# Feed-forward weights held resident for the last two chunks in SBUF that the scan has finished with, plus the buffer order and weight-ring bookkeeping this needs

A Trainium2 kernel in raw Bass, reviewed for correctness before it was run.

## The reference

~~~python
import numpy as np
import jax
import jax.numpy as jnp
def _softmax(x, axis=-1):
    return jax.nn.softmax(x, axis=axis)
def _gelu(x):
    return jax.nn.gelu(x, approximate=True)
def _silu(x):
    return jax.nn.silu(x)
def _sigmoid(x):
    return jax.nn.sigmoid(x)
def _layernorm(x, axis=-1, eps=1e-05):
    m = jnp.mean(x, axis=axis, keepdims=True)
    v = jnp.var(x, axis=axis, keepdims=True)
    return (x - m) / jnp.sqrt(v + eps)
def _scatter_add(tgt, idx, src, axis=0):
    return tgt.at[idx].add(src)
def _segment_sum(src, seg, n):
    return jax.ops.segment_sum(src, seg, n)
kernel_name = 'mk_sandwich_d1_jaxref_r4_856e08'
def setup_inputs(seed: int=0):
    np.random.seed(seed)
    _w = jnp.asarray
    def _L0_attn_setup():
        import jax, jax.numpy as jnp
        import numpy as np
        B_, L_, D_MODEL, D_INNER, N_, DT_RANK, K_ = (2, 512, 512, 1024, 16, 128, 4)
        def _causal_depthwise_conv(x, w, b):
            K = w.shape[0]
            L = x.shape[1]
            padded = jnp.pad(x, ((0, 0), (K - 1, 0), (0, 0)))
            out = sum((w[k] * padded[:, k:k + L, :] for k in range(K)))
            return out + b
        def _selective_scan(x, delta, Bm, Cm, A):
            b, L, d = x.shape
            n = A.shape[1]
            def step(h, inp):
                dt_t, B_t, C_t, x_t = inp
                dA = jnp.exp(dt_t[..., None] * A)
                h = dA * h + (dt_t * x_t)[..., None] * B_t[:, None, :]
                y = jnp.einsum('bdn,bn->bd', h, C_t)
                return (h, y)
            xs = (delta.transpose(1, 0, 2), Bm.transpose(1, 0, 2), Cm.transpose(1, 0, 2), x.transpose(1, 0, 2))
            h0 = jnp.zeros((b, d, n), x.dtype)
            _, ys = jax.lax.scan(step, h0, xs)
            return ys.transpose(1, 0, 2)
        key = jax.random.key(seed)
        ks = jax.random.split(key, 12)
        sc = lambda fan_in: 1.0 / np.sqrt(fan_in)
        hidden_states = jax.random.normal(ks[0], (B_, L_, D_MODEL), dtype=jnp.float32)
        W_in = jax.random.normal(ks[1], (D_MODEL, 2 * D_INNER), jnp.float32) * sc(D_MODEL)
        b_in = jnp.zeros((2 * D_INNER,), jnp.float32)
        conv_w = jax.random.normal(ks[2], (K_, D_INNER), jnp.float32) * (1.0 / np.sqrt(K_ * D_INNER))
        conv_b = jnp.zeros((D_INNER,), jnp.float32)
        W_x = jax.random.normal(ks[3], (D_INNER, DT_RANK + 2 * N_), jnp.float32) * sc(D_INNER)
        W_dt = jax.random.normal(ks[4], (DT_RANK, D_INNER), jnp.float32) * sc(DT_RANK)
        b_dt = jnp.zeros((D_INNER,), jnp.float32)
        W_out = jax.random.normal(ks[5], (D_INNER, D_MODEL), jnp.float32) * sc(D_INNER)
        b_out = jnp.zeros((D_MODEL,), jnp.float32)
        a_log = jnp.log(jnp.tile(jnp.arange(1, N_ + 1, dtype=jnp.float32)[None, :], (D_INNER, 1)))
        d_param = jnp.ones((D_INNER,), jnp.float32)
        return {'hidden_states': hidden_states, 'W_in': W_in, 'b_in': b_in, 'conv_w': conv_w, 'conv_b': conv_b, 'W_x': W_x, 'W_dt': W_dt, 'b_dt': b_dt, 'W_out': W_out, 'b_out': b_out, 'a_log': a_log, 'd_param': d_param}
    _L0_attn_in = _L0_attn_setup()
    def _L0_ffn_setup():
        import jax, jax.numpy as jnp
        import numpy as np
        HIDDEN = 512
        INTER = 2048
        SCALE = 64.0
        def fwht(x):
            orig_shape = x.shape
            n = orig_shape[-1]
            x = x.reshape(-1, n)
            h = 1
            while h < n:
                x = x.reshape(-1, n // (2 * h), 2, h)
                a, b = (x[:, :, 0, :], x[:, :, 1, :])
                x = jnp.stack([a + b, a - b], axis=2).reshape(-1, n)
                h *= 2
            return (x / jnp.sqrt(jnp.asarray(n, x.dtype))).reshape(orig_shape)
        key = jax.random.key(seed)
        ks = jax.random.split(key, 8)
        inp = jax.random.normal(ks[0], (4, 512, HIDDEN), dtype=jnp.float32)
        SU_ug = jnp.where(jax.random.bernoulli(ks[1], 0.5, (HIDDEN,)), 1.0, -1.0).astype(jnp.float32)
        SU_dp = jnp.where(jax.random.bernoulli(ks[2], 0.5, (INTER,)), 1.0, -1.0).astype(jnp.float32)
        Wscale_ug = jax.random.uniform(ks[3], (2 * INTER,), jnp.float32, 0.5, 1.5)
        Wscale_dp = jax.random.uniform(ks[4], (HIDDEN,), jnp.float32, 0.5, 1.5)
        W_up = jax.random.normal(ks[5], (INTER, HIDDEN), dtype=jnp.float32) * 0.02
        W_gate = jax.random.normal(ks[6], (INTER, HIDDEN), dtype=jnp.float32) * 0.02
        W_down = jax.random.normal(ks[7], (HIDDEN, INTER), dtype=jnp.float32) * 0.02
        return {'input': inp, 'SU_ug': SU_ug, 'SU_dp': SU_dp, 'Wscale_ug': Wscale_ug, 'Wscale_dp': Wscale_dp, 'W_up': W_up, 'W_gate': W_gate, 'W_down': W_down}
    _L0_ffn_in = _L0_ffn_setup()
    _d = {'L0_attn_hidden_states': _L0_attn_in['hidden_states'], 'L0_attn_W_in': _L0_attn_in['W_in'], 'L0_attn_b_in': _L0_attn_in['b_in'], 'L0_attn_conv_w': _L0_attn_in['conv_w'], 'L0_attn_conv_b': _L0_attn_in['conv_b'], 'L0_attn_W_x': _L0_attn_in['W_x'], 'L0_attn_W_dt': _L0_attn_in['W_dt'], 'L0_attn_b_dt': _L0_attn_in['b_dt'], 'L0_attn_W_out': _L0_attn_in['W_out'], 'L0_attn_b_out': _L0_attn_in['b_out'], 'L0_attn_a_log': _L0_attn_in['a_log'], 'L0_attn_d_param': _L0_attn_in['d_param'], 'L0_ffn_SU_ug': _L0_ffn_in['SU_ug'], 'L0_ffn_SU_dp': _L0_ffn_in['SU_dp'], 'L0_ffn_Wscale_ug': _L0_ffn_in['Wscale_ug'], 'L0_ffn_Wscale_dp': _L0_ffn_in['Wscale_dp'], 'L0_ffn_W_up': _L0_ffn_in['W_up'], 'L0_ffn_W_gate': _L0_ffn_in['W_gate'], 'L0_ffn_W_down': _L0_ffn_in['W_down']}
    _x0 = _d['L0_attn_hidden_states']
    _d['L0_attn_hidden_states'] = jax.random.normal(jax.random.fold_in(jax.random.key(seed), 1), (4, 1024, 512), dtype=_x0.dtype)
    del _x0
    return _d
def reference(L0_attn_hidden_states, L0_attn_W_in, L0_attn_b_in, L0_attn_conv_w, L0_attn_conv_b, L0_attn_W_x, L0_attn_W_dt, L0_attn_b_dt, L0_attn_W_out, L0_attn_b_out, L0_attn_a_log, L0_attn_d_param, L0_ffn_SU_ug, L0_ffn_SU_dp, L0_ffn_Wscale_ug, L0_ffn_Wscale_dp, L0_ffn_W_up, L0_ffn_W_gate, L0_ffn_W_down):
    def _L0_attn_ref(hidden_states, W_in, b_in, conv_w, conv_b, W_x, W_dt, b_dt, W_out, b_out, a_log, d_param):
        import jax, jax.numpy as jnp
        import numpy as np
        B_, L_, D_MODEL, D_INNER, N_, DT_RANK, K_ = (2, 512, 512, 1024, 16, 128, 4)
        def _causal_depthwise_conv(x, w, b):
            K = w.shape[0]
            L = x.shape[1]
            padded = jnp.pad(x, ((0, 0), (K - 1, 0), (0, 0)))
            out = sum((w[k] * padded[:, k:k + L, :] for k in range(K)))
            return out + b
        def _selective_scan(x, delta, Bm, Cm, A):
            b, L, d = x.shape
            n = A.shape[1]
            def step(h, inp):
                dt_t, B_t, C_t, x_t = inp
                dA = jnp.exp(dt_t[..., None] * A)
                h = dA * h + (dt_t * x_t)[..., None] * B_t[:, None, :]
                y = jnp.einsum('bdn,bn->bd', h, C_t)
                return (h, y)
            xs = (delta.transpose(1, 0, 2), Bm.transpose(1, 0, 2), Cm.transpose(1, 0, 2), x.transpose(1, 0, 2))
            h0 = jnp.zeros((b, d, n), x.dtype)
            _, ys = jax.lax.scan(step, h0, xs)
            return ys.transpose(1, 0, 2)
        proj = hidden_states @ W_in + b_in
        hidden, gate = jnp.split(proj, 2, axis=-1)
        conv_out = jax.nn.silu(_causal_depthwise_conv(hidden, conv_w, conv_b))
        xproj = conv_out @ W_x
        dt_in, Bm, Cm = jnp.split(xproj, [DT_RANK, DT_RANK + N_], axis=-1)
        delta = jax.nn.softplus(dt_in @ W_dt + b_dt)
        A = -jnp.exp(a_log)
        y = _selective_scan(conv_out, delta, Bm, Cm, A)
        y = y + conv_out * d_param
        y = y * jax.nn.silu(gate)
        return y @ W_out + b_out
    def _L0_ffn_ref(input, SU_ug, SU_dp, Wscale_ug, Wscale_dp, W_up, W_gate, W_down):
        import jax, jax.numpy as jnp
        import numpy as np
        HIDDEN = 512
        INTER = 2048
        SCALE = 64.0
        def fwht(x):
            orig_shape = x.shape
            n = orig_shape[-1]
            x = x.reshape(-1, n)
            h = 1
            while h < n:
                x = x.reshape(-1, n // (2 * h), 2, h)
                a, b = (x[:, :, 0, :], x[:, :, 1, :])
                x = jnp.stack([a + b, a - b], axis=2).reshape(-1, n)
                h *= 2
            return (x / jnp.sqrt(jnp.asarray(n, x.dtype))).reshape(orig_shape)
        n = SU_ug.shape[0]
        x = input.reshape(-1, n)
        x = fwht(x * SU_ug) / SCALE
        x_up = x @ W_up.T * (Wscale_ug[:INTER] * SCALE)
        x_gate = x @ W_gate.T * (Wscale_ug[INTER:] * SCALE)
        x = jax.nn.silu(x_gate) * x_up
        x = fwht(x * SU_dp) / SCALE
        x = x @ W_down.T * (Wscale_dp * SCALE)
        return x.reshape(input.shape)
    x = L0_attn_hidden_states
    x = x + _layernorm(_L0_attn_ref(_layernorm(x, axis=-1), L0_attn_W_in, L0_attn_b_in, L0_attn_conv_w, L0_attn_conv_b, L0_attn_W_x, L0_attn_W_dt, L0_attn_b_dt, L0_attn_W_out, L0_attn_b_out, L0_attn_a_log, L0_attn_d_param), axis=-1)
    x = x + _layernorm(_L0_ffn_ref(_layernorm(x, axis=-1), L0_ffn_SU_ug, L0_ffn_SU_dp, L0_ffn_Wscale_ug, L0_ffn_Wscale_dp, L0_ffn_W_up, L0_ffn_W_gate, L0_ffn_W_down), axis=-1)
    return x
_drawn_inputs = setup_inputs
def setup_inputs(seed=0):
    import zlib
    import numpy as np
    out = dict(_drawn_inputs(seed))
    spreads = {'L0_attn_b_in': (0.0, 0.1),
     'L0_attn_conv_b': (0.0, 0.1),
     'L0_attn_b_dt': (0.0, 0.8),
     'L0_attn_b_out': (0.0, 0.1),
     'L0_attn_d_param': (1.0, 0.2)}
    factors = {'L0_attn_W_x': 8.0, 'L0_attn_W_dt': 8.0, 'L0_attn_a_log': 8.0}
    for name, (base, spread) in spreads.items():
        noise = np.random.default_rng([zlib.crc32(name.encode()), seed]).standard_normal(out[name].shape)
        drawn = base * np.exp(spread * noise) if base else spread * noise
        out[name] = jnp.asarray(drawn.astype(out[name].dtype))
    for name, factor in factors.items():
        out[name] = (out[name] * factor).astype(out[name].dtype)
    return out
~~~

## The kernel before

This version passed the check below.

Parts that the change does not touch are left out, as marked.

~~~python
import concourse.bass as bass
from concourse import mybir
from contextlib import ExitStack
F32 = mybir.dt.float32
F32R = mybir.dt.float32r
ALU = mybir.AluOpType
ACT = mybir.ActivationFunctionType
P = 128
DM, DI, NST, DTR, KC = 512, 1024, 16, 128, 4
FF = 2048
BATCH, SEQ = 4, 1024
TOK = BATCH * SEQ
EPS = 1e-5
BIG = 3.0e38
T = 256
TB = T // P
NCH = TOK // T
CPB = SEQ // T
KT = DM // P
DT = DI // P
HALO = KC - 1
def wait_first(eng, sem, value, passed):
    eng.wait_ge(sem, value)
    eng.sem_inc(passed, 1)
HT = FF // P
def fused_block(nc, x, W, scratch_bc, scratch_ug, scratch_wd, out):
    TILES = 16
    with ExitStack() as once:
        def first(name, shape, dt=F32):
            return once.enter_context(nc.sbuf_tensor(name, shape, dt))
        w_down = first("had_down", [P, TILES, DM])
        had_in0 = first("had_in0", [P, KT, DM])
        wscale = first("had_wscale", [P, 1, DM])
        h128 = [first(f"h128_{s}", [P, P]) for s in ("plus", "minus")]
        split = {"y_lo": first("had_y_lo", [P, KT, DM], F32R), "y_hi": first("had_y_hi", [P, KT, DM], F32R),
                 "x_hi": first("had_x_hi", [P, KT, DM], F32R), "x_lo": first("had_x_lo", [P, KT, DM], F32R)}
        pong = first("had_pong", [P, TILES, DM])
    with ExitStack() as once:
        split["r_hi"] = first("had_r_hi", [P, KT, DM], F32R)
        split["r_lo"] = first("had_r_lo", [P, KT, DM], F32R)
        had_in1 = first("had_in1", [P, KT, DM])
        had_in2 = first("had_in2", [P, KT, DM])
    had_in = (had_in0, had_in1, had_in2)
    ctx = ExitStack()
    with ctx:
        def sb(name, shape, dt=F32):
            return ctx.enter_context(nc.sbuf_tensor(name, shape, dt))
        def pb(name, shape):
            return ctx.enter_context(nc.psum_tensor(name, shape, F32))
        def sem(name):
            return ctx.enter_context(nc.semaphore(name))
        wug = [sb(f"wug{i}", [P, 4, KT, P], F32R) for i in range(2)]
        wd = [sb(f"wd{i}", [P, 2, DM], F32R) for i in range(2)]
        fxT = [sb(f"fxT_{s}", [P, KT, T], F32R) for s in ("hi", "lo")]
        fo = sb("fo", [P, TB, DM])
        th = sb("th", [P, T])
        prod = [sb(f"prod{i}", [P, T]) for i in range(2)]
        prod_hi = [sb(f"prod_hi{i}", [P, T], F32R) for i in range(2)]
        prod_lo = [sb(f"prod_lo{i}", [P, T], F32R) for i in range(2)]
        xr = [sb(f"xr{i}", [P, TB, DM]) for i in range(2)]
        acc = {1: sb("acc1", [P, TB, DI])}
        w_out = sb("w_out", [P, DT, DM])
        h = [sb(f"h{i}", [P, DT, T]) for i in range(2)]
        acc[0] = sb("acc0", [P, TB, DI])
        gate = sb("gate", [P, DT, T])
        w_x = sb("w_x", [P, DT, DTR + 2 * NST])
        w_dt = sb("w_dt", [P, DI])
        RING = 4
        w_in = [sb(f"w_in{i}", [P, KT, P]) for i in range(RING)]
        taps = sb("taps", [P, DT, KC])
        ident = sb("ident", [P, P])
        b_in = sb("b_in", [P, 2 * DT])
        b_conv = sb("b_conv", [P, DT])
        b_dt = sb("b_dt", [P, DT])
        d_skip = sb("d_skip", [P, DT])
        b_out = sb("b_out", [P, DM])
        a_neg = sb("a_neg", [P, DT, NST])
        half = sb("half", [P, TB])
        half_gate = sb("half_gate", [P, 2 * HT])
        su_ug = sb("su_ug", [P, KT])
        su_dp = sb("su_dp", [P, HT])
        gate_up = sb("gate_up", [P, HT])
        row_scale = sb("row_scale", [P, HT])
        xb = sb("xb", [P, TB, DM])
        ob = sb("ob", [P, TB, DM])
        NORMS = ("x", "o", "f", "z")
        stats, mv, veps, rstd, mrs, shift = ({w: sb(f"{name}_{w}", [P, TB] + ([k] if k else [])) for w in NORMS}
                                             for name, k in (("stats", 6), ("mv", 2), ("veps", 0), ("rstd", 0), ("mrs", 0), ("shift", 0)))
        xnT = [sb(f"xnT{i}", [P, KT, T]) for i in range(2)]
        hid = sb("hid", [P, DT, HALO + T])
        tap = [sb(f"tap{i}", [P, HALO, T]) for i in range(2)]
        conv = [sb(f"conv{i}", [P, DT, T]) for i in range(2)]
        delta = [sb(f"delta{i}", [P, DT, T]) for i in range(2)]
        u = sb("u", [P, DT, T])
        dt_rows = sb("dt_rows", [P, TB, DTR])
        dtin = sb("dtin", [P, T])
        bc = sb("bc", [TB * 2 * NST, P])
        bcT = [sb(f"bcT{i}", [P, TB, 2 * NST]) for i in range(2)]
        NBG = 2
        NG = NST // NBG
        bb = [sb(f"bb{i}", [P, NBG, T]) for i in range(2)]
        dbx = [sb(f"dbx{i}", [P, DT, T]) for i in range(2)]
        carry = sb("carry", [P, NST, DT])
        da0 = sb("da0", [P, NST, DT])
        NQ, DQ = 4, DT // 4
        hT = pb("hT", [P, DI])
        da = [pb(f"decay{i}", [P, DQ, T]) for i in range(2)]
        pM = pb("pM", [P, 2, T])
        pF = pb("pF", [P, 2, T])
        pD = [pb(f"pD{i}", [P, DM]) for i in range(TB)]
        loaded = sem("loaded"); loaded_late = sem("loaded_late"); setup_d = sem("setup_d"); setup_p = sem("setup_p"); setup_a = sem("setup_a")
        x_in = sem("x_in"); res_in = [sem("res_in0"), sem("res_in1")]; out_stored = [sem("out_stored0"), sem("out_stored1")]
        w_piece = [sem(f"w_piece{i}") for i in range(RING)]
        ug_in = [sem("ug_in0"), sem("ug_in1")]; wd_in = [sem("wd_in0"), sem("wd_in1")]
        stats_done, mv_done, veps_done, rstd_done, mrs_done, shift_done = (
            {w: sem(f"{name}_{w}_done") for w in NORMS} for name in ("stats", "mv", "veps", "rstd", "mrs", "shift"))
        xn_done = sem("xn_done"); fn_done = sem("fn_done"); on_done = sem("on_done"); zn_done = sem("zn_done")
        z_evac = sem("z_evac"); x2_done = sem("x2_done"); z_added = sem("z_added")
        da_zeroed = sem("da_zeroed"); halo_done = sem("halo_done")
        m_filled = sem("m_filled"); m_evac = sem("m_evac")
        tap_done = sem("tap_done"); tap_added = sem("tap_added"); conv_done = sem("conv_done"); gate_done = sem("gate_done")
        bc_stored = sem("bc_stored")
        bb_in = [sem("bb_in0"), sem("bb_in1")]
        delta_done = sem("delta_done"); u_done = sem("u_done")
        da_done = sem("da_done"); da0_raw = sem("da0_raw"); da0_done = sem("da0_done"); inject_done = sem("inject_done")
        prod_done = sem("prod_done"); dbx_done = sem("dbx_done"); half_done = sem("half_done"); scan_done = sem("scan_done")
        carry_done = sem("carry_done"); h_turned = sem("h_turned"); acc_done = sem("acc_done")
        x_turned = sem("x_turned"); xT_evac = sem("xT_evac"); fx_turned = sem("fx_turned"); fx_hi = sem("fx_hi"); fx_lo = sem("fx_lo")
        y_turned = sem("y_turned"); y_skip = sem("y_skip"); y_gated = sem("y_gated"); out_mm = sem("out_mm")
        ug_mm = sem("ug_mm"); tanh_done = sem("tanh_done"); silu_done = sem("silu_done"); p_done = sem("p_done")
        p_hi = sem("p_hi"); p_lo = sem("p_lo"); down_mm = sem("down_mm")
        NLOAD, NLATE = 11, 3
        w_out_in = sem("w_out_in"); down_in = [sem("down_in0"), sem("down_in1")]; wscale_in = sem("wscale_in")
        had_loaded = [sem(f"had_loaded{i}") for i in range(len(had_in))]
        had_setup = sem("had_setup"); first_tap = sem("first_tap"); turned_dve = sem("turned_dve"); turned_pool = sem("turned_pool")
        had_mm = sem("had_mm"); had_hi = sem("had_hi"); had_lo = sem("had_lo")
        had_stored = {name: sem(f"had_stored_{name}") for name in split}
        sp_passed, dve_passed, pool_passed = (sem(f"{e}_passed") for e in ("sp", "dve", "pool"))
        SLOTS = 2 * NST
        LAST = NCH + 2
        SPARE = (NCH - 2) * HT
        def chunk(c):
            return c if 0 <= c < NCH else None
        M_AFTER_FRONT = [("hid", i) for i in range(4)]
        M_DELTA = [("rows", 0), ("turn", 0)] + [("dt", i) for i in range(4)]
        M_SEQ = [(kind, 0, i) for kind, i in M_AFTER_FRONT + M_DELTA]
        T_SEQ = [("x", 0, 0)]
        PIECES = [("hid", 0, dt) for dt in range(DT)]
# ... lines 149 to 161 left out
            if cur is not None:
                M_SEQ += [("gate", cur, i) for i in range(2)]
                PIECES += [("gate", cur, dt) for dt in range(DT)]
                T_SEQ += [("h", cur, 0)]
            if back is not None:
                T_SEQ += [("y", back, 1)]
            if front is not None:
                M_SEQ += [(kind, front, i) for kind, i in M_DELTA]
            if cur is not None:
                M_SEQ += [("gate", cur, i) for i in range(2, 4)]
                T_SEQ += [("h", cur, i) for i in range(1, TB * (NST - 1))]
        M_NO = {use: i for i, use in enumerate(M_SEQ)}
        T_NO = {use: i for i, use in enumerate(T_SEQ)}
        PIECE_NO = {use: i for i, use in enumerate(PIECES)}
        def gate_up_bank(no):
            return da[0] if no >= SPARE and no % 2 else pF
        def bank_users(no):
            return no - 1 if no > SPARE else no
        def saves(c):
            return (c + 1) % CPB != 0
        def restarts(c):
            return c % CPB == 0
        def save_no(c, n):
            return NST * sum(saves(i) for i in range(c)) + n + 1
        def inject_no(c, part):
            return 2 * sum(not restarts(i) for i in range(c)) + part + 1
        def prod_no(c, i):
            return (NST + 1) * sum(not restarts(j) for j in range(c)) + i + 1
        PE_HID = {0: (0, range(0, 2)), 1: (0, range(2, 8)), 2: (1, range(0, 2)), 3: (1, range(2, 8)),
                  4: (2, range(0, 2)), 5: (2, range(2, 8)), 6: (3, range(0, 2)), 7: (3, range(2, 8))}
        PE_OUT = {8: range(0, 1), 9: range(1, 4), 10: range(4, 5), 11: range(5, 8), 12: range(8, 9), 13: range(9, 12),
                  14: range(12, 13), 15: range(13, 16)}
        PE_GATE = {16: (0, range(0, 2)), 17: (0, range(2, 8)), 18: (1, range(0, 2)), 19: (1, range(2, 8)),
                   28: (2, range(0, 2)), 29: (2, range(2, 8)), 30: (3, range(0, 2)), 31: (3, range(2, 8))}
        PE_XPROJ = {20: range(0, 4), 21: range(4, 12), 22: range(12, 16)}
        PE_DT = {24: 0, 25: 1, 26: 2, 27: 3}
        UG_SLOT = {2 + 2 * ft: ft for ft in range(HT - 1)}
        DOWN_SLOT = {7 + 2 * ft: ft for ft in range(HT - 3)}
        DOWN_LATE = {3: HT - 2, 5: HT - 1}
        ACT_HID = {2: 0, 4: 1, 6: 2, 8: 3}
        ACT_TAPS = {8: 0, 9: 1, 10: 2, 12: 3, 13: 4, 14: 5, 15: 6, 16: 7}
        DVE_OUT = {12: 0, 16: 1}
        ACT_GATE = {18: 0, 20: 1, 30: 2}
        ACT_DT = {25: 0, 26: 1, 27: 2, 28: 3}
        POOL_ADDS = {5: (0,), 6: (1, 2), 7: (3, 4), 8: (5, 6), 9: (7,)}
        GROUPS = [("up", 0)] + [("down", q) for q in range(KT)] + [("up", q) for q in range(1, KT)] + [("gate", q) for q in range(KT)]
        NTILE = KT * len(GROUPS)
        UG_GROUPS = [g for g, (name, q) in enumerate(GROUPS) if name != "down"]
        SETS = ["x" if g % 2 == 0 else "y" for g in range(8)] + ["r"] * (len(GROUPS) - 8)
# ... lines 211 to 213 left out
        IN_BUF = dict(zip(UG_GROUPS, (0, 0, 1, 2, 0, 1, 2, 0)))
# ... lines 215 to 227 left out
        HAD_PE, HAD_EVAC, HAD_STORE, HAD_LOAD = ({(c, k): [] for c in range(2) for k in range(SLOTS)} for i in range(4))
# ... lines 229 to 247 left out
        DVE_COLS = 352
# ... lines 249 to 254 left out
        def butterfly(eng, i, stride, cols, done, count):
# ... lines 256 to 261 left out
            eng.tensor_tensor(d1, s0, s1, ALU.subtract).then_inc(done, 1)
        block = ctx.enter_context(nc.Block())
        def run(front0, slot):
            front0()
            for c in range(LAST + 1):
                for k in range(SLOTS):
                    slot(c, k, chunk(c), chunk(c + 1), chunk(c - 1), chunk(c - 2), chunk(c - 3))
        def rows_of(t, j):
            return t[j, :, :].rearrange("(a p) m -> p a m", p=P)
        @block.sync
        def _(sp):
            def load_pieces(kind, j, pair):
                no = PIECE_NO[kind, j, 2 * pair]
                if no >= RING:
                    old = PIECES[no - RING]
                    wait_first(sp, m_filled, M_NO[old[0], old[1], old[2] // 2] + 1, sp_passed)
                for a in range(2):
                    unit = 2 * pair + a + (DT if kind == "gate" else 0)
                    sp.dma_start(w_in[(no + a) % RING][:, :, :], W["W_in"][unit, :, :, :]).then_inc(w_piece[(no + a) % RING], 16)
            def load_x(j):
                if j:
                    wait_first(sp, x_turned, j, sp_passed)
                sp.dma_start(xb[:, :, :], rows_of(x, j)).then_inc(x_in, 16)
            def load_ug(j, ft):
                no = j * HT + ft
                if no >= 2:
                    wait_first(sp, ug_mm, no - 1, sp_passed)
                if no == 0:
                    for part in ("r_hi", "r_lo"):
                        wait_first(sp, had_stored[part], 16 * SETS.count("r"), sp_passed)
                sp.dma_start(wug[no % 2][:, :, :, :].bitcast(F32), scratch_ug[ft, :, :, :].rearrange("p s (k m) -> p s k m", k=KT)).then_inc(ug_in[no % 2], 16)
            def load_wd(j, ft):
                no = j * HT + ft
                if no >= 2:
                    wait_first(sp, down_mm, no - 1, sp_passed)
                if no == 0:
                    wait_first(sp, had_mm, NTILE, sp_passed)
                sp.dma_start(wd[no % 2][:, :, :].bitcast(F32), scratch_wd[ft, :, :, :]).then_inc(wd_in[no % 2], 16)
            def store_bc(j):
                wait_first(sp, m_evac, M_NO["turn", j, 0] + 1, sp_passed)
                for tb in range(TB):
                    sp.dma_start(scratch_bc[j:j + 1, :, tb * P:(tb + 1) * P].rearrange("a n t -> (a n) t"),
                                 bc[2 * NST * tb:2 * NST * (tb + 1), :]).then_inc(bc_stored, 16)
            def b_rows(j, g):
                if g < 2:
                    wait_first(sp, bc_stored, 16 * TB * (j + 1), sp_passed)
                if NG * j + g >= 2:
                    wait_first(sp, dbx_done, j * NST + NBG * (g - 1), sp_passed)
                sp.dma_start(bb[g % 2][:, :, :],
                             scratch_bc[j:j + 1, NBG * g:NBG * (g + 1), :].broadcast_to([P, NBG, T])).then_inc(bb_in[g % 2], 16)
            def load_res(j):
                if j >= 2:
                    wait_first(sp, out_stored[j % 2], 16 * (j // 2), sp_passed)
                if j == 0:
                    wait_first(sp, had_stored["y_lo"], 16 * SETS.count("y"), sp_passed)
                sp.dma_start(xr[j % 2][:, :, :], rows_of(x, j)).then_inc(res_in[j % 2], 16)
            def store_out(j):
                wait_first(sp, z_added, j + 1, sp_passed)
                sp.dma_start(rows_of(out, j), xr[j % 2][:, :, :]).then_inc(out_stored[j % 2], 16)
            def load_had(g):
                name, q = GROUPS[g]
                older = [i for i in UG_GROUPS if i < g and IN_BUF[i] == IN_BUF[g]]
                if older or IN_BUF[g]:
                    wait_first(sp, had_mm, KT * ((older[-1] if older else KT) + 1), sp_passed)
                sp.dma_start(had_in[IN_BUF[g]][:, :, :], W[f"W_{name}"].rearrange("(k p) f -> p k f", p=P)[:, :, DM * q:DM * (q + 1)]
                             ).then_inc(had_loaded[IN_BUF[g]], 16)
            def store_had(g):
                name, q = GROUPS[g]
                for s, (part, done) in enumerate((("hi", had_hi), ("lo", had_lo))):
                    wait_first(sp, done, KT * (g + 1), sp_passed)
                    place = f"{SETS[g]}_{part}"
                    if name == "down":
                        dst = scratch_wd[KT * q:KT * (q + 1), :, s, :]
                    else:
                        dst = scratch_ug[KT * q:KT * (q + 1), :, 2 * (name == "gate") + s, :]
                    sp.dma_start(dst.rearrange("a p m -> p a m"), split[place][:, :, :].bitcast(F32)).then_inc(had_stored[place], 16)
            def load_down(i):
                tiles = slice(TILES // 2 * i, TILES // 2 * (i + 1))
                sp.dma_start(w_down[:, tiles, :], W["W_down"].rearrange("(k p) m -> p k m", p=P)[:, tiles, :]).then_inc(down_in[i], 16)
            def load_out():
                for part in ("x_hi", "x_lo"):
                    wait_first(sp, had_stored[part], 16 * SETS.count("x"), sp_passed)
                sp.dma_start(w_out[:, :, :], W["W_out"].rearrange("(k p) n -> p k n", p=P)).then_inc(w_out_in, 16)
            def front0():
# ... lines 346 to 410 left out
            for j in (NCH - 2, NCH - 1):
                sp.wait_ge(out_stored[j % 2], 16 * (NCH // 2))
        @block.tensor
        def _(pe):
# ... lines 415 to 433 left out
            def turn_x(j):
                pe.wait_ge(xn_done, TB * (j + 1))
                begin_t(("x", j, 0))
                for kt in range(KT):
                    for tb in range(TB):
                        mm = pe.transpose(hT[:, kt * T + tb * P:kt * T + (tb + 1) * P], xb[:, tb, kt * P:(kt + 1) * P], ident[:, :])
                mm.then_inc(x_turned, 1)
            def turn_f(j):
                pe.wait_ge(fn_done, TB * (j + 1))
                begin_t(("f", j, 0))
                for kt in range(KT):
                    for tb in range(TB):
                        mm = pe.transpose(hT[:, kt * T + tb * P:kt * T + (tb + 1) * P], ob[:, tb, kt * P:(kt + 1) * P], ident[:, :])
                mm.then_inc(fx_turned, 1)
            def turn_y(j, i):
                if i == 0:
                    pe.wait_ge(acc_done, NST * TB * (j + 1))
                begin_t(("y", j, i))
                for a in range(DT // 2):
                    dt = DT // 2 * i + a
                    for tb in range(TB):
                        mm = pe.transpose(hT[:, a * T + tb * P:a * T + (tb + 1) * P], acc[j % 2][:, tb, dt * P:(dt + 1) * P], ident[:, :])
                mm.then_inc(y_turned, 1)
            def turn_h(j, n, tb):
                if tb == 0:
                    pe.wait_ge(scan_done, NQ * (NST * j + n + 1))
                begin_t(("h", j, TB * n + tb))
                for dt in range(DT):
                    mm = pe.transpose(hT[:, dt * P:(dt + 1) * P], h[n % 2][:, dt, tb * P:(tb + 1) * P], ident[:, :])
                mm.then_inc(h_turned, 1)
            def in_proj(kind, j, pair, steps):
                for i in steps:
# ... lines 466 to 474 left out
                    if i == 2 * KT - 1:
                        mm.then_inc(m_filled, 1)
            def x_proj(j, steps):
                for i in steps:
# ... lines 479 to 484 left out
                    if i == TB * DT - 1:
                        mm.then_inc(m_filled, 1)
            def turn_rows(j):
                begin_m(("turn", j, 0))
                pe.transpose(pM[0:TB * 2 * NST, 1, 0:P], bcT[j % 2][:, :, :].rearrange("p a n -> p (a n)"), ident[:, :])
                for tb in range(TB):
                    mm = pe.transpose(pM[:, 0, tb * P:(tb + 1) * P], dt_rows[:, tb, :], ident[:, :])
                mm.then_inc(m_filled, 1)
            def dt_proj(j, pair):
                begin_m(("dt", j, pair))
                for a in range(2):
                    dt = 2 * pair + a
                    mm = pe.matmul(pM[:, a, :], w_dt[:, dt * P:(dt + 1) * P], dtin[:, :], start=True, stop=True)
                mm.then_inc(m_filled, 1)
            def out_proj(j, steps):
                for i in steps:
                    tb, dt = divmod(i, DT)
                    if dt == 0:
                        begin_m(("out", j, tb))
                    if i == 0:
                        pe.wait_ge(y_gated, j + 1)
                        if j == 0:
                            pe.wait_ge(w_out_in, 16)
                    o = pM[:, :, :].rearrange("p a t -> p (a t)")
                    mm = pe.matmul(o, gate[:, dt, tb * P:(tb + 1) * P], w_out[:, dt, :], start=(dt == 0), stop=(dt == DT - 1))
                    if dt == DT - 1:
                        mm.then_inc(m_filled, 1)
            PASSES = ((0, 0), (0, 1), (1, 0))
            def up_gate(j, ft):
                no = j * HT + ft
                pe.wait_ge(ug_in[no % 2], 16 * (no // 2 + 1))
                if ft == 0:
                    pe.wait_ge(fx_lo, 2 * (j + 1))
                if no:
                    pe.wait_ge(p_done, bank_users(no))
                else:
                    pe.wait_ge(had_lo, NTILE)
                if no == SPARE + 1:
                    pe.wait_ge(scan_done, NQ * NST * NCH)
                for which in (1, 0):
                    for kt in range(KT):
                        for i, (a, b) in enumerate(PASSES):
                            mm = pe.matmul(gate_up_bank(no)[:, which, :], wug[no % 2][:, 2 * which + a, kt, :], fxT[b][:, kt, :],
                                           start=(kt == 0 and i == 0), stop=(kt == KT - 1 and i == len(PASSES) - 1))
                mm.then_inc(ug_mm, 1)
            def down(j, ft):
                no = j * HT + ft
                pe.wait_ge(wd_in[no % 2], 16 * (no // 2 + 1))
                pe.wait_ge(p_lo, no + 1)
                if ft == 0 and j:
                    pe.wait_ge(z_evac, TB * j)
                split = (prod_hi[no % 2], prod_lo[no % 2])
                for tb in range(TB):
                    for i, (a, b) in enumerate(PASSES):
                        mm = pe.matmul(pD[tb][:, :], split[a][:, tb * P:(tb + 1) * P], wd[no % 2][:, b, :],
                                       start=(ft == 0 and i == 0), stop=(ft == HT - 1 and i == len(PASSES) - 1))
                mm.then_inc(down_mm, 1)
            def had(o, i):
                g, r = divmod(o, KT)
                if i == 0:
                    if o == 0:
                        pe.wait_ge(had_setup, 5)
                    if o == KT:
                        pe.wait_ge(turned_dve, 16)
                        pe.wait_ge(turned_pool, 16)
                    if o >= len(had_bank):
                        pe.wait_ge(had_lo, o - len(had_bank) + 1)
                    if g in UG_GROUPS and r == 0:
                        pe.wait_ge(had_loaded[IN_BUF[g]], 16 * (in_use(g) + 1))
                if g in UG_GROUPS:
                    src, last, minus = had_in[IN_BUF[g]][:, i, :], i == KT - 1, (r & i).bit_count() % 2
                else:
                    src, last, minus = w_down[:, KT * GROUPS[g][1] + r, :], True, 0
                mm = pe.matmul(had_bank[o % len(had_bank)], h128[minus][:, :], src, start=(i == 0), stop=last)
                if last:
                    mm.then_inc(had_mm, 1)
            def slot(c, k, cur, front, back, ff, fold):
                in_slot(c, k, cur, front, back, ff, fold)
                for o, i in HAD_PE.get((c, k), ()):
                    had(o, i)
            def in_slot(c, k, cur, front, back, ff, fold):
                n, tb = divmod(k, 2)
                if k == 0:
                    if front is not None:
# ... lines 569 to 639 left out
        def _(act):
# ... lines 641 to 660 left out
            def f_hi(j):
# ... lines 662 to 664 left out
                if j:
                    act.wait_ge(ug_mm, HT * j)
                for i in range(2):
                    act.activation(fxT[0][:, 2 * i:2 * i + 2, :].rearrange("p k t -> p (k t)"), hT[:, i * DM:(i + 1) * DM],
# ... lines 669 to 677 left out
            def conv_taps(j, dt):
                if dt == 0 and j >= 2:
                    act.wait_ge(y_gated, j - 1)
                act.wait_ge(m_evac, M_NO["hid", j, dt // 2] + 1)
                if DT * j + dt >= 2:
# ... lines 683 to 688 left out
            def conv_silu(j):
                act.wait_ge(tap_added, HALO * DT * (j + 1))
                act.activation(conv[j % 2][:, :, :], conv[j % 2][:, :, :], ACT.Silu).then_inc(conv_done, 1)
            def x_proj(j):
                full(("rows", j, 0))
# ... lines 694 to 707 left out
            def softplus(j):
                act.wait_ge(m_evac, M_NO["dt", j, 3] + 1)
                act.activation(delta[j % 2][:, :, :], delta[j % 2][:, :, :], ACT.Softplus).then_inc(delta_done, 1)
            def first_decay(j):
                act.wait_ge(da0_raw, j + 1)
                act.activation(da0[:, :, :], da0[:, :, :], ACT.Exp).then_inc(da0_done, 1)
            def exps(c, n, quarters):
                for q in quarters:
# ... lines 716 to 719 left out
                    else:
                        act.wait_ge(scan_done, NQ * (NST * c + n) + q - 1)
                    for i in range(DQ):
                        dt = DQ * q + i
# ... lines 724 to 736 left out
            def gate_silu(j):
                act.wait_ge(m_evac, M_NO["gate", j, 3] + 1)
                act.activation(gate[:, :, :], gate[:, :, :], ACT.Silu).then_inc(gate_done, 1)
            def tanh(j, ft):
                no = j * HT + ft
                act.wait_ge(ug_mm, no + 1)
                if no:
                    act.wait_ge(silu_done, no)
                act.activation(th[:, :], gate_up_bank(no)[:, 1, :], ACT.Tanh, scale=half_gate[:, HT + ft:HT + ft + 1]).then_inc(tanh_done, 1)
            def high(j, ft):
                no = j * HT + ft
                act.wait_ge(p_done, no + 1)
                if no >= 2:
                    act.wait_ge(down_mm, no - 1)
                act.activation(prod_hi[no % 2][:, :], prod[no % 2][:, :], ACT.Copy).then_inc(p_hi, 1)
            def down_evac(j):
                act.wait_ge(down_mm, HT * (j + 1))
                if j:
                    act.wait_ge(z_added, j)
                for tb in range(TB):
                    act.activation(fo[:, tb, :], pD[tb][:, :], ACT.Copy).then_inc(z_evac, 1)
            def slot(c, k, cur, front, back, ff, fold):
                n, s = divmod(k, 2)
# ... lines 760 to 835 left out
        def _(dve):
# ... lines 837 to 863 left out
            def scan(c, n, q):
# ... lines 865 to 874 left out
                if q == 0 and NST * c + n >= 2:
                    dve.wait_ge(h_turned, TB * (NST * c + n - 1))
                    old, m = divmod(NST * c + n - 2, NST)
                    if saves(old):
                        dve.wait_ge(carry_done, save_no(old, m))
                tiles = slice(q * DQ, (q + 1) * DQ)
                row = lambda t: t.rearrange("p d t -> p (d t)")
                dve.wait_ge(da_done, NQ * (NST * c + n) + q + 1)
                dve.tensor_tensor_scan(row(h[n % 2][:, tiles, :]), row(da[q % 2][:, :, :]), row(dbx[n % 2][:, tiles, :]), 0.0,
                                       ALU.mult, ALU.add).then_inc(scan_done, 1)
            def add_h(c, n, tb):
                i = NST * TB * c + TB * n + tb
                cn = bcT[c % 2][:, tb, NST + n:NST + n + 1]
                dve.wait_ge(h_turned, i + 1)
                if c == 1 and n == 0 and tb == 0:
                    dve.wait_ge(had_stored["y_hi"], 16 * SETS.count("y"))
# ... lines 891 to 902 left out
            def f_low(j):
                for i in range(2):
                    dve.wait_ge(fx_hi, 2 * j + i + 1)
                    part = lambda t: t[:, 2 * i:2 * i + 2, :].rearrange("p k t -> p (k t)")
                    dve.tensor_tensor(part(fxT[1]), hT[:, i * DM:(i + 1) * DM], part(fxT[0]).bitcast(F32),
                                      ALU.subtract).then_inc(fx_lo, 1)
            def silu_up(j, ft):
                no = j * HT + ft
                dve.wait_ge(tanh_done, no + 1)
                if no >= 2:
                    dve.wait_ge(p_lo, no - 1)
                dve.scalar_tensor_tensor(prod[no % 2][:, :], th[:, :], 1.0, gate_up_bank(no)[:, 1, :], ALU.add, ALU.mult).then_inc(silu_done, 1)
                dve.wait_ge(silu_done, no + 1)
                dve.tensor_tensor(prod[no % 2][:, :], gate_up_bank(no)[:, 0, :], prod[no % 2][:, :], ALU.mult).then_inc(p_done, 1)
            def had_low(o):
                g, r = divmod(o, KT)
# ... lines 919 to 1009 left out
        def _(pool):
# ... lines 1011 to 1019 left out
            def make_u(c, i):
                tiles = slice(i * DT // 2, (i + 1) * DT // 2)
                if i == 0:
                    pool.wait_ge(delta_done, c + 1)
                    pool.wait_ge(conv_done, c + 1)
                    if c:
                        pool.wait_ge(dbx_done, NST * c)
                pool.tensor_tensor(u[:, tiles, :], delta[c % 2][:, tiles, :], conv[c % 2][:, tiles, :], ALU.mult).then_inc(u_done, 1)
            def halo(j):
                if restarts(j):
# ... lines 1030 to 1032 left out
            def save(c, n):
                if not saves(c):
                    return
                if any(saves(i) and not restarts(i + 1) for i in range(c)):
                    pool.wait_ge(inject_done, inject_no(c - 1 if restarts(c) else c, 1 if restarts(c) else (0 if n < NST - 2 else 1)))
                wait_first(pool, scan_done, NQ * (NST * c + n + 1), pool_passed)
                pool.tensor_copy(carry[:, n, :], h[n % 2][:, :, T - 1]).then_inc(carry_done, 1)
            def inject(c, part):
                which = (slice(0, NST - 2), slice(NST - 2, NST))[part]
                pool.wait_ge(carry_done, save_no(c - 1, which.stop - 1))
                if part == 0:
                    pool.wait_ge(da0_done, c + 1)
                pool.tensor_tensor(da0[:, which, :], da0[:, which, :], carry[:, which, :], ALU.mult).then_inc(inject_done, 1)
            def product(c, n, tiles, done, count):
                g = n // NBG
                rows = bb[g % 2][:, n % NBG:n % NBG + 1, :].broadcast_to([P, tiles.stop - tiles.start, T])
                pool.tensor_tensor(dbx[n % 2][:, tiles, :], u[:, tiles, :], rows,
                                   ALU.mult).then_inc(done if restarts(c) else prod_done, 1)
                if restarts(c):
                    return
                pool.wait_ge(inject_done, inject_no(c, 0 if n < NST - 2 else 1))
                pool.wait_ge(prod_done, count)
                pool.tensor_tensor(dbx[n % 2][:, tiles, 0], dbx[n % 2][:, tiles, 0], da0[:, n, tiles], ALU.add).then_inc(done, 1)
            def first_product(c, i):
                if i == 0:
                    pool.wait_ge(bb_in[0], 16 * (NG // 2 * c + 1))
                    if c:
                        save(c - 1, NST - 2)
                        pool.wait_ge(scan_done, NQ * (NST * c - 1))
                make_u(c, i)
                pool.wait_ge(u_done, 2 * c + i + 1)
# ... lines 1064 to 1066 left out
            def b_times_u(c, n):
# ... lines 1068 to 1070 left out
                if n >= 2:
                    save(c, n - 2)
                    pool.wait_ge(scan_done, NQ * (NST * c + n - 1))
                elif c:
                    save(c - 1, NST - 1)
                    pool.wait_ge(scan_done, NQ * NST * c)
                product(c, n, slice(0, DT), dbx_done, prod_no(c, n + 1))
            def decay0(c):
# ... lines 1079 to 1086 left out
            def gating(j):
                pool.wait_ge(y_skip, DT * (j + 1))
                pool.wait_ge(gate_done, j + 1)
                pool.tensor_tensor(gate[:, :, :], conv[j % 2][:, :, :], gate[:, :, :], ALU.mult).then_inc(y_gated, 1)
            def add_taps(j, dt):
                pool.wait_ge(tap_done, DT * (j - 1) + dt + 1)
                for k in range(HALO):
                    no = HALO * (DT * j + dt) + k
                    if k:
                        pool.wait_ge(tap_added, no)
                    pool.tensor_tensor(conv[j % 2][:, dt, :], conv[j % 2][:, dt, :], tap[dt % 2][:, k, :], ALU.add).then_inc(tap_added, 1)
            def low(j, ft):
                no = j * HT + ft
                pool.wait_ge(p_hi, no + 1)
                if no >= 2:
                    pool.wait_ge(down_mm, no - 1)
                pool.tensor_tensor(prod_lo[no % 2][:, :], prod[no % 2][:, :], prod_hi[no % 2][:, :].bitcast(F32),
                                   ALU.subtract).then_inc(p_lo, 1)
# ... lines 1105 to 1172 left out
_INS = ['L0_attn_hidden_states', 'L0_attn_W_in', 'L0_attn_b_in', 'L0_attn_conv_w', 'L0_attn_conv_b', 'L0_attn_W_x',
# ... lines 1174 to 1176 left out
def kernel(**inputs):
# ... lines 1178 to 1182 left out
    def give(name, a):
        a = np.ascontiguousarray(a)
        arrays[f"in_{name}"] = a
        W[name] = nc.dram_tensor(f"in_{name}", a.shape, mybir.dt.from_np(a.dtype), kind="ExternalInput").ap()
# ... lines 1187 to 1206 left out
    out = nc.dram_tensor("out", (TOK, DM), F32, kind="ExternalOutput").ap()
    scratch_bc = nc.dram_tensor("scratch_bc", (NCH, 2 * NST, T), F32, kind="Internal").ap()
    x = W["hidden_states"].rearrange("b l m -> (b l) m").rearrange("(c t) m -> c t m", t=T)
    scratch_ug = nc.dram_tensor("scratch_ug", (HT, P, 4, DM), F32, kind="Internal").ap()
    scratch_wd = nc.dram_tensor("scratch_wd", (HT, P, 2, DM), F32, kind="Internal").ap()
# ... lines 1212 to 1215 left out
~~~

## The change

The last two chunks run their feed-forward part while little or no scan work remains, so the scan's large buffers fall idle. The change overlays six pairs of gate/up and down weight tiles (`KEPT = range(2, 8)`) on `h`, `acc0`, `dbx`, `delta`, `conv0` and `u`, loads them once during chunk `NCH - 2`, and uses them again in chunk `NCH - 1` without another load. The scan buffers are moved next to each other so that the overlay lands on whole regions. The two-slot weight rings are renumbered with `RINGED`/`RING_NO` so that they count only the tiles still streamed.

~~~diff
--- before.py
+++ after.py
@@ -40,8 +40,18 @@
         split["r_lo"] = first("had_r_lo", [P, KT, DM], F32R)
         had_in1 = first("had_in1", [P, KT, DM])
         had_in2 = first("had_in2", [P, KT, DM])
     had_in = (had_in0, had_in1, had_in2)
+    KEPT = range(2, 8)
+    kept_ug, kept_wd = {}, {}
+    with ExitStack() as once:
+        once.enter_context(nc.sbuf_tensor("tail_pad0", [P, 8 * KT * T + 7 * T + 3 * TB * DM + TB * DI + DT * DM], F32))
+        for place, i in enumerate((4, 5, None, 1, 2, 0, 3)):
+            if i is None:
+                once.enter_context(nc.sbuf_tensor("tail_pad1", [P, DT, T], F32))
+            else:
+                kept_ug[i] = once.enter_context(nc.sbuf_tensor(f"kept_ug{i}", [P, 4, KT, P], F32R))
+                kept_wd[i] = once.enter_context(nc.sbuf_tensor(f"kept_wd{i}", [P, 2, DM], F32R))
     ctx = ExitStack()
     with ctx:
         def sb(name, shape, dt=F32):
             return ctx.enter_context(nc.sbuf_tensor(name, shape, dt))
@@ -62,8 +72,13 @@
         w_out = sb("w_out", [P, DT, DM])
         h = [sb(f"h{i}", [P, DT, T]) for i in range(2)]
         acc[0] = sb("acc0", [P, TB, DI])
         gate = sb("gate", [P, DT, T])
+        dbx = [sb(f"dbx{i}", [P, DT, T]) for i in range(2)]
+        delta = {1: sb("delta1", [P, DT, T])}
+        conv = {0: sb("conv0", [P, DT, T])}
+        delta[0] = sb("delta0", [P, DT, T])
+        u = sb("u", [P, DT, T])
         w_x = sb("w_x", [P, DT, DTR + 2 * NST])
         w_dt = sb("w_dt", [P, DI])
         RING = 4
         w_in = [sb(f"w_in{i}", [P, KT, P]) for i in range(RING)]
@@ -88,19 +103,16 @@
                                              for name, k in (("stats", 6), ("mv", 2), ("veps", 0), ("rstd", 0), ("mrs", 0), ("shift", 0)))
         xnT = [sb(f"xnT{i}", [P, KT, T]) for i in range(2)]
         hid = sb("hid", [P, DT, HALO + T])
         tap = [sb(f"tap{i}", [P, HALO, T]) for i in range(2)]
-        conv = [sb(f"conv{i}", [P, DT, T]) for i in range(2)]
-        delta = [sb(f"delta{i}", [P, DT, T]) for i in range(2)]
-        u = sb("u", [P, DT, T])
+        conv[1] = sb("conv1", [P, DT, T])
         dt_rows = sb("dt_rows", [P, TB, DTR])
         dtin = sb("dtin", [P, T])
         bc = sb("bc", [TB * 2 * NST, P])
         bcT = [sb(f"bcT{i}", [P, TB, 2 * NST]) for i in range(2)]
         NBG = 2
         NG = NST // NBG
         bb = [sb(f"bb{i}", [P, NBG, T]) for i in range(2)]
-        dbx = [sb(f"dbx{i}", [P, DT, T]) for i in range(2)]
         carry = sb("carry", [P, NST, DT])
         da0 = sb("da0", [P, NST, DT])
         NQ, DQ = 4, DT // 4
         hT = pb("hT", [P, DI])
@@ -110,8 +122,9 @@
         pD = [pb(f"pD{i}", [P, DM]) for i in range(TB)]
         loaded = sem("loaded"); loaded_late = sem("loaded_late"); setup_d = sem("setup_d"); setup_p = sem("setup_p"); setup_a = sem("setup_a")
         x_in = sem("x_in"); res_in = [sem("res_in0"), sem("res_in1")]; out_stored = [sem("out_stored0"), sem("out_stored1")]
         w_piece = [sem(f"w_piece{i}") for i in range(RING)]
+        ug_kept, wd_kept = ([sem(f"{name}_kept{i}") for i in range(len(KEPT))] for name in ("ug", "wd"))
         ug_in = [sem("ug_in0"), sem("ug_in1")]; wd_in = [sem("wd_in0"), sem("wd_in1")]
         stats_done, mv_done, veps_done, rstd_done, mrs_done, shift_done = (
             {w: sem(f"{name}_{w}_done") for w in NORMS} for name in ("stats", "mv", "veps", "rstd", "mrs", "shift"))
         xn_done = sem("xn_done"); fn_done = sem("fn_done"); on_done = sem("on_done"); zn_done = sem("zn_done")
@@ -176,8 +189,17 @@
         def gate_up_bank(no):
             return da[0] if no >= SPARE and no % 2 else pF
         def bank_users(no):
             return no - 1 if no > SPARE else no
+        def kept(no):
+            j, ft = divmod(no, HT)
+            return ft - KEPT.start if j >= NCH - 2 and ft in KEPT else None
+        RINGED = [no for no in range(NCH * HT) if kept(no) is None]
+        RING_NO = {no: i for i, no in enumerate(RINGED)}
+        def ug_tile(no):
+            return wug[RING_NO[no] % 2] if kept(no) is None else kept_ug[kept(no)]
+        def wd_tile(no):
+            return wd[RING_NO[no] % 2] if kept(no) is None else kept_wd[kept(no)]
         def saves(c):
             return (c + 1) % CPB != 0
         def restarts(c):
             return c % CPB == 0
@@ -281,23 +303,42 @@
             def load_x(j):
                 if j:
                     wait_first(sp, x_turned, j, sp_passed)
                 sp.dma_start(xb[:, :, :], rows_of(x, j)).then_inc(x_in, 16)
+            def free_kept(i):
+                wait_first(sp, y_gated, NCH - 1, sp_passed)
+                if i in (1, 2, 3):
+                    wait_first(sp, scan_done, NQ * NST * NCH, sp_passed)
+                if i in (4, 5):
+                    wait_first(sp, h_turned, TB * NST * NCH, sp_passed)
             def load_ug(j, ft):
                 no = j * HT + ft
-                if no >= 2:
-                    wait_first(sp, ug_mm, no - 1, sp_passed)
+                if kept(no) is not None:
+                    if j == NCH - 2:
+                        free_kept(kept(no))
+                        sp.dma_start(kept_ug[kept(no)][:, :, :, :].bitcast(F32), scratch_ug[ft, :, :, :].rearrange("p s (k m) -> p s k m", k=KT)
+                                     ).then_inc(ug_kept[kept(no)], 16)
+                    return
+                i = RING_NO[no]
+                if i >= 2:
+                    wait_first(sp, ug_mm, RINGED[i - 2] + 1, sp_passed)
                 if no == 0:
                     for part in ("r_hi", "r_lo"):
                         wait_first(sp, had_stored[part], 16 * SETS.count("r"), sp_passed)
-                sp.dma_start(wug[no % 2][:, :, :, :].bitcast(F32), scratch_ug[ft, :, :, :].rearrange("p s (k m) -> p s k m", k=KT)).then_inc(ug_in[no % 2], 16)
+                sp.dma_start(wug[i % 2][:, :, :, :].bitcast(F32), scratch_ug[ft, :, :, :].rearrange("p s (k m) -> p s k m", k=KT)).then_inc(ug_in[i % 2], 16)
             def load_wd(j, ft):
                 no = j * HT + ft
-                if no >= 2:
-                    wait_first(sp, down_mm, no - 1, sp_passed)
+                if kept(no) is not None:
+                    if j == NCH - 2:
+                        free_kept(kept(no))
+                        sp.dma_start(kept_wd[kept(no)][:, :, :].bitcast(F32), scratch_wd[ft, :, :, :]).then_inc(wd_kept[kept(no)], 16)
+                    return
+                i = RING_NO[no]
+                if i >= 2:
+                    wait_first(sp, down_mm, RINGED[i - 2] + 1, sp_passed)
                 if no == 0:
                     wait_first(sp, had_mm, NTILE, sp_passed)
-                sp.dma_start(wd[no % 2][:, :, :].bitcast(F32), scratch_wd[ft, :, :, :]).then_inc(wd_in[no % 2], 16)
+                sp.dma_start(wd[i % 2][:, :, :].bitcast(F32), scratch_wd[ft, :, :, :]).then_inc(wd_in[i % 2], 16)
             def store_bc(j):
                 wait_first(sp, m_evac, M_NO["turn", j, 0] + 1, sp_passed)
                 for tb in range(TB):
                     sp.dma_start(scratch_bc[j:j + 1, :, tb * P:(tb + 1) * P].rearrange("a n t -> (a n) t"),
@@ -511,9 +552,12 @@
                         mm.then_inc(m_filled, 1)
             PASSES = ((0, 0), (0, 1), (1, 0))
             def up_gate(j, ft):
                 no = j * HT + ft
-                pe.wait_ge(ug_in[no % 2], 16 * (no // 2 + 1))
+                if kept(no) is None:
+                    pe.wait_ge(ug_in[RING_NO[no] % 2], 16 * (RING_NO[no] // 2 + 1))
+                else:
+                    pe.wait_ge(ug_kept[kept(no)], 16)
                 if ft == 0:
                     pe.wait_ge(fx_lo, 2 * (j + 1))
                 if no:
                     pe.wait_ge(p_done, bank_users(no))
@@ -523,21 +567,24 @@
                     pe.wait_ge(scan_done, NQ * NST * NCH)
                 for which in (1, 0):
                     for kt in range(KT):
                         for i, (a, b) in enumerate(PASSES):
-                            mm = pe.matmul(gate_up_bank(no)[:, which, :], wug[no % 2][:, 2 * which + a, kt, :], fxT[b][:, kt, :],
+                            mm = pe.matmul(gate_up_bank(no)[:, which, :], ug_tile(no)[:, 2 * which + a, kt, :], fxT[b][:, kt, :],
                                            start=(kt == 0 and i == 0), stop=(kt == KT - 1 and i == len(PASSES) - 1))
                 mm.then_inc(ug_mm, 1)
             def down(j, ft):
                 no = j * HT + ft
-                pe.wait_ge(wd_in[no % 2], 16 * (no // 2 + 1))
+                if kept(no) is None:
+                    pe.wait_ge(wd_in[RING_NO[no] % 2], 16 * (RING_NO[no] // 2 + 1))
+                else:
+                    pe.wait_ge(wd_kept[kept(no)], 16)
                 pe.wait_ge(p_lo, no + 1)
                 if ft == 0 and j:
                     pe.wait_ge(z_evac, TB * j)
                 split = (prod_hi[no % 2], prod_lo[no % 2])
                 for tb in range(TB):
                     for i, (a, b) in enumerate(PASSES):
-                        mm = pe.matmul(pD[tb][:, :], split[a][:, tb * P:(tb + 1) * P], wd[no % 2][:, b, :],
+                        mm = pe.matmul(pD[tb][:, :], split[a][:, tb * P:(tb + 1) * P], wd_tile(no)[:, b, :],
                                        start=(ft == 0 and i == 0), stop=(ft == HT - 1 and i == len(PASSES) - 1))
                 mm.then_inc(down_mm, 1)
             def had(o, i):
                 g, r = divmod(o, KT)
~~~

## The check

The check is the build for the chip, then a run in the instruction-level simulator with its race detector on. The run must end, and the outputs must be finite and agree with the reference within bounds. The ways it can end:

A. it passes
B. a data race: two accesses to the same memory (SBUF, PSUM or DRAM) that nothing orders, a PSUM bank conflict among them
C. a semaphore race: a wait that different increments can meet, or an increment or clear that is not ordered with a wait and can change what the wait sees
D. deadlock or hang: instructions wait on each other for ever, whether the build finds the cycle, the simulator stops, or the run times out
E. NaN or inf turns up in an output or on the way
F. wrong values: finite, but they differ from the reference by more than the check allows
G. a read of memory that was never written or still holds another tile's data, or an access out of bounds
H. the build refuses the kernel: no space, an operand or instruction that the hardware rules do not allow, or a check of the builder such as low-precision accumulation
I. the chip stops the program with an error

## The review, before the run

**Overlay addresses (least trusted).** Sizes are in fp32 words per partition.
- The buffers ahead of `h0` are `wug` 4096, `wd` 2048, `fxT` 2048, `fo` 1024, `th` and the `prod` family 1792, `xr` 2048, `acc1` 2048 and `w_out` 4096. They total 19200.
- `tail_pad0` is 8192+1792+3072+2048+4096 = 19200, so the overlay starts exactly at `h0`.
- Each kept pair is 2048+1024 = 3072. Relative to `h0`, the pairs and what lies under them are:
  - 4 at 0–3072: `h0`, lower `h1`.
  - 5 at 3072–6144: upper `h1`, `acc0`.
  - `tail_pad1` at 6144–8192: exactly `gate`.
  - 1 at 8192–11264: `dbx0`, lower `dbx1`.
  - 2 at 11264–14336: upper `dbx1`, `delta1`.
  - 0 at 14336–17408: `conv0`, lower `delta0`.
  - 3 at 17408–20480: upper `delta0`, `u`.
- `w_x` begins at 20480 and is untouched. `gate`, `acc1` and `conv1`, which chunk 15 still needs at c=16, are not covered.
- The moved buffers begin at word 27392, where `had_pong` ends, so they gain no overlap with the Hadamard stage. Total space is unchanged.

**Last users against `free_kept`.**
- `conv0`, `delta0` and `acc0` belong to chunk 14. `y_gated >= 15` is the end of `gating(14)`. That follows `y_skip`, `turn_y(14)` and hence every scan and decay of chunk 14.
- `dbx`, `delta1` and `u` are live through chunk 15. `scan_done >= 4*16*16 = 1024` covers the last scan, and `scan` waits on `da_done` and on the products. The non-restart product waits on `prod_done`, so its read of `u` has finished. `decay0(15)` reaches the scan through `da0_done` and `inject`.
- `h` is read last by `turn_h(15, 15, 1)`; `h_turned >= 512` is the full total. The Pool `save` of chunk 14 precedes it through `carry_done`, and chunk 15 does not save.
- The `(1, 2, 3)` and `(4, 5)` tests match the map above. No later chunk writes these buffers, so the tiles survive chunk 15.

**Deadlock on the in-order SP queue.** Each new wait is implied by the wait it replaces.
- `load_ug(14,2)` used to need `up_gate(14,0)`, which follows `out_proj(14)` on PE and so `y_gated` 15.
- `load_ug(14,3)` used to need `up_gate(14,1)`, which itself waits for 1024 scans (`no == SPARE + 1`).
- `load_ug(14,6)` used to need `up_gate(14,4)` at slot 10. That comes after `out_proj(15)` at slot 8, whose `y_gated` 16 implies `h_turned` 512.
- The `wd` loads used to wait on later PE work still. SP therefore cannot block where it did not block before.

**Ring counts.**
- For no < 226, `RING_NO[no]` equals `no` and the old waits return unchanged.
- (14,8) has ring number 226, slot 0, and waits for `ug_mm >= 225`, the completion of (14,0), the previous holder. (14,9) waits for 226.
- PE waits `16 * (RING_NO[no] // 2 + 1)`, which equals the loads issued on that parity.
- Only one load per ring semaphore is in flight, because the next waits for the matmul that consumed the previous one. That avoids the shared-counter trap on the Trainium skill's page "DMA: Bandwidth & Descriptors".
- Each kept tile has its own semaphores, raised once by 16 and waited at 16 in both chunks. The first wait orders load before read, and the second use only reads.

**Semaphore number.** About 112 become 124, against 256 in hardware.

**Scratch DRAM.** Kept loads follow on SP the earlier waits for the stored Hadamard results.

**Build.** `conv` and `delta` become dictionaries with keys 0 and 1; every visible use indexes by `% 2`. Kept tiles have the same shape, dtype and bitcast as `wug`/`wd`. Using a tensor after its allocation scope closes is already done for the `had_*` buffers.

**Uninitialised reads and numerics.** Each kept tile is written whole. Matmul order, passes and values are unchanged.

What remains is code not shown: a late use of a covered buffer as scratch, or an iteration over `conv` or `delta`. Nothing visible suggests either.

A 88%, B 5%, C 1%, D 2%, E 0.5%, F 1%, G 0.5%, H 2%, I 0%.
Forecast: A.

## The result

The version passed the check. It also gave the right result on a Trainium2 chip.

## An earlier try

An earlier version of this change failed with a data race:

~~~text
RaceCondition: Single-core race (core 0)
WRITE(kept_ug1) without proper synchronization with prior op WRITE(gate) which is Activation instruction #3728, but this WRITE is only synchronized with Activation instructions through #3725. The current op is SDMA packets on HWDGE queue of SP (qSPDynamicHW) engines 0,1,2,3,4,5,6,7,8,9,10,11,12,13,14,15 (#962 on engine 0).
Prior Instruction I-26001 : ACT Activation wait:S[m_evac]>=254 out=[dt.float32@gate_set:[[2048, 128], [1, 2048]]] in=[dt.float32@gate_set:[[2048, 128], [1, 2048]], 0, 1, 0] func=ActivationFunctionType.Silu  update:S[gate_done]++1
Current Instruction I-2670 :  SP DMACopy out=[dt.float32@kept_ug1_set:[[2048, 128], [1, 2048]]] in=[dt.float32@scratch_ug_set+786432:[[2048, 128], [1, 2048]]] queue=qSPDynamicHW mode=Copy oob_is_err=True cce_op=AluOpType.bypass single_packet=False ant_dge_precooked=True  update:S[ug_kept1]+=16
~~~

From that version to this one:

~~~diff
--- before.py
+++ after.py
@@ -38,19 +38,19 @@
     with ExitStack() as once:
         split["r_hi"] = first("had_r_hi", [P, KT, DM], F32R)
         split["r_lo"] = first("had_r_lo", [P, KT, DM], F32R)
         had_in1 = first("had_in1", [P, KT, DM])
         had_in2 = first("had_in2", [P, KT, DM])
     had_in = (had_in0, had_in1, had_in2)
     KEPT = range(2, 8)
     kept_ug, kept_wd = {}, {}
     with ExitStack() as once:
-        once.enter_context(nc.sbuf_tensor("tail_pad0", [P, 7 * KT * T + 2 * TB * DM + 7 * T + TB * DM + TB * DI + DT * DM], F32))
+        once.enter_context(nc.sbuf_tensor("tail_pad0", [P, 8 * KT * T + 7 * T + 3 * TB * DM + TB * DI + DT * DM], F32))
         for place, i in enumerate((4, 5, None, 1, 2, 0, 3)):
             if i is None:
                 once.enter_context(nc.sbuf_tensor("tail_pad1", [P, DT, T], F32))
             else:
                 kept_ug[i] = once.enter_context(nc.sbuf_tensor(f"kept_ug{i}", [P, 4, KT, P], F32R))
                 kept_wd[i] = once.enter_context(nc.sbuf_tensor(f"kept_wd{i}", [P, 2, DM], F32R))
     ctx = ExitStack()
     with ctx:
         def sb(name, shape, dt=F32):
~~~

## Which parts matter

Each of these was run through the same check:

- the change without its part at lines 285 to 299 (from `def load_ug(j, ft):`) of the kernel before: deadlocked ("DeadlockException: Deadlock detected! / simulate(): machine quiescent with 5 timeline(s) still parked — deadlock: /   core 0 I-18492: parked on SemWait { wait: SyncWait { sync_type: semaphore, id: 114, ant_name: Some("ug_kept0"), wait_mode: sem_ge_imm, wait_value: Some(16), wait_reg: None }, receive_overhead_ns: 12 }")
- the change without its part at lines 515 to 527 (from `pe.wait_ge(ug_in[no % 2], 16 * (no // 2 + 1))`) of the kernel before: deadlocked ("DeadlockException: Deadlock detected! / simulate(): machine quiescent with 5 timeline(s) still parked — deadlock: /   core 0 I-18551: parked on SemWait { wait: SyncWait { sync_type: semaphore, id: 126, ant_name: Some("ug_in0"), wait_mode: sem_ge_imm, wait_value: Some(1840), wait_reg: None }, receive_overhead_ns: 12 }")
- the change without its part at lines 532 to 539 (from `pe.wait_ge(wd_in[no % 2], 16 * (no // 2 + 1))`) of the kernel before: deadlocked ("DeadlockException: Deadlock detected! / simulate(): machine quiescent with 6 timeline(s) still parked — deadlock: /   core 0 I-18581: parked on SemWait { wait: SyncWait { sync_type: semaphore, id: 128, ant_name: Some("wd_in0"), wait_mode: sem_ge_imm, wait_value: Some(1824), wait_reg: None }, receive_overhead_ns: 12 }")

## Why

**The overlay starts in the right word.** The kept tiles have no address of their own. They land where `tail_pad0` ends.
- In fp32 words per partition, `wug` (4096), `wd` (2048) and `fxT` (2048) make 8192, which is `8 * KT * T`.
- `7 * T` covers `th` and the six `prod` tiles. `3 * TB * DM` covers `fo` and `xr`. `TB * DI + DT * DM` covers `acc1` and `w_out`.
- The sum is 19200, which is where `h0` starts.

The earlier try decides this point. Its pad had `7 * KT * T`, so it was 1024 words short at 18176. Relative to `h0`, `gate` is 6144–8192, and `kept_ug1` then covered 7168–9216, which takes in the upper half of `gate`.

The tool named exactly that pair: `WRITE(kept_ug1)` against `WRITE(gate)`. The source offset 786432 is 3 × 262144, so the transfer was `ft` 3, kept index 1. `free_kept(1)` waits for `y_gated` and `scan_done`, and neither orders the Silu in `gate_silu`. That Silu waits for `m_evac` 254. With 16 `pM` uses per chunk and the two `out` uses of chunk 15 last, this is chunk 15's gate. The whole repair was one pad term.

**Each tile waits for the last user beneath it.**
- Pair 0 lies on `conv0` and lower `delta0`, both chunk 14's, and needs only `wait_first(sp, y_gated, NCH - 1, sp_passed)`.
- Pairs 1, 2 and 3 touch `dbx`, `delta1` or `u`, which chunk 15 uses, and add `scan_done` at 4·16·16 = 1024.
- Pairs 4 and 5 lie on `h` and `acc0` and add `h_turned` at 2·16·16 = 512.
- `gate` is skipped by `tail_pad1`.

Dropping one of these extra waits was not run.

**Loader and consumers agree on which tiles are streamed.** Three runs each left out one side, and all deadlocked.
- Without the new loads, PE waits for `ug_kept0` at 16, and nothing in the old `load_ug` raises it.
- Without the new `up_gate`, PE parks at `ug_in0` 1840 = 16·115, which is no = 228, or (14,4). The 115th load on that slot is ring number 228, (14,10). It waits for `ug_mm` at `RINGED[226] + 1` = 233, the end of (14,8). On PE (14,4) comes before (14,8), so PE waits for a load that waits for later PE work. By then trips 226 and 227 had been let through by the loads of (14,8) and (14,9) and had read those weights; that is reasoning, not a reported result.
- Without the new `down`, PE parks at `wd_in0` 1824 = 16·114, no = 226, or (14,2). The 114th load on that slot is now (14,8). Its own wait, `down_mm` at 225, asks only for (14,0), which precedes (14,2) on PE. SP must therefore have been held earlier in its queue; the printed message does not show where.

**Ring reuse.** (14,8) is ring number 226 and reuses the slot of ring number 224, (14,0). `RINGED[i - 2] + 1` gives 225, the completion of that holder. Keeping `no - 1` would have asked for 231; that was not run.

**SP does not block anew.** The old `load_ug(14,2)` already needed `ug_mm` 225, the old `load_ug(14,3)` needed (14,1), which waits for `scan_done` 1024, and the old `load_ug(14,6)` needed (14,4) at slot 10. The last comes after `out_proj` of chunk 15 starts at slot 8, which waits for `y_gated` 16. The new waits are no later than these, and the run ended.

**Not settled.** No run tests the split of waits in `free_kept` tile by tile, and the gain in time is not shown.

## On a chip

The version also gave the right result on a Trainium2 chip, but one right result does not try every interleaving of the kept loads with the scan. The Trainium skill's page "DMA: Bandwidth & Descriptors" says that data has landed only at the full semaphore increment, and the code waits for 16 on a separate semaphore per kept tile. That the simulator's ordering covers every case on the chip rests on nothing shown.

## The review in hindsight

The review was right, and the deciding step was the address table: it summed both the pad and the buffers before `h0`, got 19200 twice, and listed what lies under each pair. The earlier try failed precisely there, with a pad 1024 words short, so naming "Overlay addresses (least trusted)" was well placed. The same table would have shown `kept_ug1` on `gate` before any run.

Its ring arithmetic, with (14,8) as ring number 226 on slot 0, agrees with where two of the left-out runs parked.

One margin was stated too loosely: "About 112 become 124, against 256 in hardware." The count is right, but `ug_kept0` is the fifteenth semaphore declared in the block and the deadlock message gives it id 114. If ids run consecutively, they start at 100 and the last is 223, leaving 32. The conclusion stands.

## What to carry to other kernels

When one buffer is laid over others by means of a padding allocation, add up the pad and every buffer before the target in words, and list which tensor lies under each overlaid piece. Then match each piece's waits to the last users, on every engine, of exactly those tensors; a pad one term short moved a correct wait onto the wrong buffer. When some trips leave a ring, renumber loads and consumers together, because a consumer that keeps the old count can take another trip's load for its own, or wait for increments that come too late or never.
